# A change to a kernel

A Trainium2 kernel in raw Bass. Each change is traced through the code before it is run; then its result is given, and at the end why.

## The inputs

From the reference program:

~~~python
kernel_name = 'mk_flamingo_gated_d1_seqx_r4_95a286'
~~~

The reference program's inputs, by name, type and shape:

~~~text
x: float32 [8, 512, 256]
ctx_1024: float32 [8, 512, 256]
g_xattn: float32 [1]
g_ffn: float32 [1]
L0_xattn_Wq: float32 [256, 256]
L0_xattn_bq: float32 [256]
L0_xattn_Wk: float32 [256, 256]
L0_xattn_bk: float32 [256]
L0_xattn_Wv: float32 [256, 256]
L0_xattn_bv: float32 [256]
L0_xattn_Wo: float32 [256, 256]
L0_xattn_bo: float32 [256]
L0_ffn_clip_x: float32 [1]
L0_ffn_clip_down: float32 [1]
L0_ffn_w_gate: float32 [704, 256]
L0_ffn_w_up: float32 [704, 256]
L0_ffn_w_down: float32 [256, 704]
~~~

## The kernel

This version passes the check below. Parts that the changes do not touch are left out, as marked.

~~~python
from contextlib import ExitStack
import numpy as np
import concourse.bass as bass
from concourse import mybir
F32 = mybir.dt.float32
BF16 = mybir.dt.bfloat16
ALU = mybir.AluOpType
ACT = mybir.ActivationFunctionType
AX = mybir.AxisListType
B, S, D = 8, 512, 256
H, HD = 16, 16
INNER = 704
P = 128
NT = B * S // P
TPB = S // P
KC = D // P
HPU = 4
UPB = H // HPU
NU = B * UPB
TERMS_Q = (0, 0, 0, 1, 1, 2)
TERMS_K = (0, 1, 2, 0, 1, 0)
NTERM = len(TERMS_Q)
ROWS = NTERM * HD
MROWS = 2
EPS = 1e-5
QMAX = 127.0
MAGIC = 12582912.0
SCALE = HD ** -0.5
NI = INNER // P
REST = INNER - NI * P
NIC = NI + 1
NROW = 2 * NIC + KC * NIC * P // D
PAIRS = NT // 8
SLOTS = 2 * NI + 1
DMA = 16
def over_batches(eng, body, count, peel_last):
    body(0)
    with eng.Fori(1, count - 1 if peel_last else count) as b:
        body(b)
    if peel_last:
        body(count - 1)
def wait_if(eng, sem, value):
    if not isinstance(value, int) or value > 0:
        eng.wait_ge(sem, value)
def is_first(b):
    return isinstance(b, int) and b == 0
def beyond_second(b):
    return not isinstance(b, int) or b >= 2
def is_last(b):
    return isinstance(b, int) and b == B - 1
def build(nc, a, scratch, out_dram):
    top = ExitStack()
    with top:
        def sb(stack, name, shape, dt=F32):
            return stack.enter_context(nc.sbuf_tensor(name, shape, dt))
        def ps(stack, name, shape, dt=F32):
            return stack.enter_context(nc.psum_tensor(name, shape, dt))
        def sem(name):
            return top.enter_context(nc.semaphore(name))
        X = sb(top, "X", [P, NT, D])
        V = sb(top, "V", [P, NT, D])
# ... lines 62 to 72 left out
        wf = sb(top, "wf", [P, NROW, D])
# ... lines 74 to 79 left out
        WD = NROW - KC
        wgT = sb(top, "wgT", [P, KC, NIC * P], BF16)
        wuT = sb(top, "wuT", [P, KC, NIC * P], BF16)
# ... lines 83 to 85 left out
        LN_CONST = (0.5, 0.25, 1.0 / D, EPS, -0.5)
# ... lines 87 to 92 left out
        LN_STEPS = 9
# ... lines 94 to 114 left out
        def ln_power(eng, k, b):
            eng.wait_ge(ln_step[k], LN_STEPS * (b + 1))
            nc.gpsimd.tensor_tensor(rstd[:, bass.ds(TPB * b, TPB)], ln_tmp[k][7][:], ln_const[:, 4, :], ALU.pow).then_inc(ln_ready[k], 1)
# ... lines 118 to 127 left out
        NLOAD = 2 * NTERM * DMA
        def load_unit(sp, b, g, which=(0, 1)):
            both = ((k6[g], TERMS_K, 2), (q6[g], TERMS_Q, 0))
            for dst, terms, c0 in (both[w] for w in which):
                for t, n in enumerate(terms):
                    src = scratch[n, c0 + g // 2, (g % 2) * 64:(g % 2) * 64 + 64, bass.ds(b * S, S)]
                    sp.dma_start(dst[t * HD:(t + 1) * HD, :, :], src.rearrange("(h d) t -> d h t", d=HD)).then_inc(unit_in[g], DMA)
# ... lines 135 to 186 left out
        NSTORE = 3 * DMA
        def lag(b, i, n):
            return TPB * b + (i - n)
        def tiles(eng, step, lags):
            def body(b):
                for i in range(TPB):
                    step(TPB * b + i, i, False)
            over_batches(eng, body, B, False)
            for i in range(lags):
                step(NT + i, i, True)
        def behind(T, n):
            return not isinstance(T, int) or T >= n
        CONSTS = 6
        with nc.Block() as block:
# ... lines 201 to 204 left out
                def store(b, hf):
                    wait_if(sp, lo_ready, TPB * b + 2 * hf + 2)
                    for n in range(3):
                        sp.dma_start(scr_v[n, :, :, bass.ds(b * S + hf * 2 * P, 2 * P)], parts[hf][n][:]).then_inc(stored[hf], DMA)
                def body(b, unit=None):
                    for hf in range(2):
                        if not is_first(b):
                            sp.wait_ge(v_ready, TPB * (b - 1) + 2 * hf + 2)
                            sp.dma_start(ctx[hf][:], ctx_v[:, :, bass.ds(b * S + hf * 2 * P, 2 * P)]).then_inc(ctx_in[hf], DMA)
                            store(b - 1, hf)
                        if unit is not None:
                            load_unit(sp, 0, unit, (hf,))
                x_v = a["x"].rearrange("(t p) d -> p t d", p=P)
                def load_x(i, lo, hi):
                    sp.dma_start(X[:, lo:hi, :], x_v[:, lo:hi, :]).then_inc(x_in[i], DMA)
# ... lines 220 to 287 left out
                def body(b):
                    for i in range(TPB):
                        step(TPB * b + i, b, i, False)
# ... lines 291 to 297 left out
            def _(act):
                def step(T, b, i, tail):
# ... lines 300 to 311 left out
                    if behind(T, 1) and tail < 2:
# ... lines 313 to 316 left out
                        nc.scalar.activation(parts[j // 2][0][:, :, (j % 2) * P:(j % 2 + 1) * P],
                                             qkT_ps[j % 2][:].rearrange("p (c t) -> p c t", c=4), ACT.Copy).then_inc(hi_ready, 1)
                def body(b):
                    for i in range(TPB):
                        step(TPB * b + i, b, i, 0)
                act.wait_ge(gate_in, DMA)
                nc.scalar.activation(tanhg[:], gates[:, 0:2], ACT.Tanh).then_inc(tanh_ready, 1)
                nc.scalar.activation(clipe[:], gates[:, 2:4], ACT.Exp, scale=-1.0).then_inc(tanh_ready, 1)
                over_batches(act, body, B, False)
                step(NT, B, 0, 1)
                step(NT + 1, B, 1, 2)
            @block.vector
            def _(dve):
                def step(T, i, tail):
                    r = i % 2
                    if not tail:
                        if behind(T, 2):
                            dve.wait_ge(xT_ready, T - 1)
                        nc.vector.tensor_scalar(xn[r][:], X[:, bass.ds(T, 1), :].rearrange("p o d -> p (o d)"),
                                                mean[:, bass.ds(T, 1)], rstd[:, bass.ds(T, 1)], ALU.subtract, ALU.mult).then_inc(xn_ready, 1)
                    if behind(T, 1) and tail < 2:
                        j = (i - 1) % TPB
# ... lines 339 to 348 left out
                        nc.vector.tensor_tensor(rs_v[:, :, 0:hh], src[:, :, hh:HD], sin_v[:, :, 0:hh], ALU.mult)
                        nc.vector.tensor_tensor(rs_v[:, :, hh:HD], src[:, :, 0:hh], sin_v[:, :, hh:HD], ALU.mult).then_inc(rot_ready, 1)
                    if behind(T, 2):
                        j = (i - 2) % TPB
# ... lines 353 to 358 left out
                def statistics(b, i):
                    for t in (2 * i, 2 * i + 1):
                        nc.vector.bn_stats(stats[:, bass.ds(TPB * b + t, 1), :].rearrange("p o s -> p (o s)"),
                                           X[:, bass.ds(TPB * b + t, 1), :].rearrange("p o d -> p (o d)")).then_inc(stats_ready[0], 1)
                def body(b):
                    dve.wait_ge(ln_ready[0], b + 1)
                    for i in range(TPB):
                        step(TPB * b + i, i, 0)
                        if not is_last(b):
                            if i < 2:
                                statistics(b + 1, i)
                            if i == 2:
                                ln_moments(nc.vector, dve, 0, b + 1)
                            if i == 3 and not is_first(b):
                                nc.vector.tensor_reduce(wmax[:, bass.ds(2 * (b - 1), 2)], wf[:, bass.ds(2 * (b - 1), 2), :], op=ALU.max,
                                                        axis=AX.X, apply_absolute_value=True)
                        elif i < KC:
                            nc.vector.tensor_reduce(wmax[:, WD + i:WD + i + 1], wd[:, i, 0:INNER], op=ALU.max, axis=AX.X,
                                                    apply_absolute_value=True).then_inc(w_step, 1)
# ... lines 378 to 404 left out
                dve.wait_ge(tanh_ready, 2)
                nc.vector.tensor_scalar(clips[:], clipe[:], 1.0, QMAX, ALU.add, ALU.mult).then_inc(clip_step, 1)
                dve.wait_ge(clip_step, 1)
                nc.vector.reciprocal(clips[:], clips[:])
# ... lines 409 to 416 left out
            def _(pool):
                def step(T, i, tail):
                    if behind(T, 1) and tail < 2:
                        q = (i - 1) % 2
                        pool.wait_ge(rot_ready, T)
                        if behind(T, 3):
                            pool.wait_ge(qkT_ready, T - 2)
                        nc.gpsimd.tensor_tensor(qk[q][:], rc[q][:], rs[q][:], ALU.add).then_inc(roped, 1)
                    if behind(T, 2):
                        j = (i - 2) % TPB
                        pool.wait_ge(mid_ready, T - 1)
                        nc.gpsimd.tensor_tensor(parts[j // 2][2][:, :, (j % 2) * P:(j % 2 + 1) * P], r1[i % 2][:],
                                                parts[j // 2][1][:, :, (j % 2) * P:(j % 2 + 1) * P], ALU.subtract).then_inc(lo_ready, 1)
                def body(b):
                    for i in range(TPB):
                        step(TPB * b + i, i, 0)
                        if i == 2 and not is_last(b):
                            ln_power(pool, 0, b + 1)
                nc.gpsimd.memset(b_raw[:], 0.0).then_inc(b_zero, 1)
                for i, value in enumerate(LN_CONST):
                    nc.gpsimd.memset(ln_const[:, i, :], value).then_inc(ln_const_ready, 1)
                for m, value in ((ident, 0.0), (identb, 0.0), (onesf, 1.0), (onesb, 1.0)):
                    nc.gpsimd.memset(m[:], value).then_inc(const_ready, 1)
                pool.wait_ge(const_ready, 4)
                for m in (ident, identb):
# ... lines 442 to 502 left out
        def bank(i):
            return i % 3 if i < 15 else 1
        def wait_bank_read(eng, read, u, i):
            n = 16 * u + i
            back = {0: 4, 1: 2, 2: 4, 15: 2}.get(i, 3)
            if not isinstance(n, int) or n >= back:
                eng.wait_ge(read, n - back + 1)
        NWT = 5
        mx_bf = [m[:].bitcast(BF16).rearrange("p (n q) -> p n q", q=P) for m in mx_ps]
        tail_ps = [mx_ps[1][:], mx_ps[2][:]]
        def is_tail(b):
            return isinstance(b, int) and b == B
        with nc.Block() as block:
            @block.sync
            def _(sp):
                def max_rows(n, g):
                    sp.wait_ge(mrow_ready, n + 1)
                    for i in range(MROWS):
                        sp.dma_start(q6[g][ROWS + i:ROWS + i + 1, :, :].rearrange("o h (t p) -> o (h t) p", p=P),
                                     mrow[g % 2][i * HPU * TPB:(i + 1) * HPU * TPB, :]).then_inc(mrow_in[g], DMA)
                def body(b):
                    for g in range(UPB):
                        u = UPB * b + g
                        nb, ng = (b + 1, g - 1) if g else (b, 3)
                        if not (is_last(b) and g):
                            if not (is_first(b) and g == 0):
                                sp.wait_ge(st_ready, 16 * u)
                            load_unit(sp, nb, ng)
                        if not (is_last(b) and g == 3):
                            max_rows(u + 1, (g + 1) % UPB)
# ... lines 533 to 539 left out
                def max_taken(b, g):
                    pe.wait_ge(mrow_ready, UPB * b + g + 2)
                def scores(b, g, kt, h):
                    u, i = UPB * b + g, HPU * kt + h
                    wait_bank_read(pe, exp_done, u, i)
                    nc.tensor.matmul(st_ps[bank(i)][:], k6[g][:, h, kt * P:(kt + 1) * P], q6[g][:, h, :], start=True, stop=True).then_inc(st_ready, 1)
                def query_scores(b, g, h, qt):
                    i = TPB * h + qt
                    wait_bank_read(pe, mx_read, UPB * b + g, i)
                    nc.tensor.matmul(mx_ps[bank(i)][:], q6[g][0:ROWS, h, qt * P:(qt + 1) * P], k6[g][0:ROWS, h, :],
                                     start=True, stop=True).then_inc(mx_ready, 1)
                def weigh(b, g, kt):
                    u = UPB * b + g
                    pe.wait_ge(exp_done, 16 * u + HPU * (kt + 1))
                    if kt == 0:
                        pe.wait_ge(v_unit, u + 1)
                        if not (is_first(b) and g == 0):
                            pe.wait_ge(oT_ready, u)
                    for h in range(HPU):
                        last = nc.tensor.matmul(pv_ps[32 * h:32 * h + 32, :], v_u[g % 2][:, kt, h, :], prob[kt % 2][:, h, :],
                                                start=(kt == 0), stop=(kt == TPB - 1))
                    last.then_inc(pv_done, 1)
                def max_transpose(b, g):
                    u = UPB * b + g
                    pe.wait_ge(msplit_ready, u + 2)
                    if is_first(b) and g < 2:
                        wait_if(pe, mrow_ready, u + 1)
                    else:
                        pe.wait_ge(attn_ready, u - 1)
                    nc.tensor.transpose(misc_ps[0:2 * HPU * TPB, 0:P // 2].bitcast(BF16),
                                        msplit[(g + 1) % 2][:].rearrange("p n c -> p (n c)"), identb[:]).then_inc(maxT_ready, 1)
                jobs = [wfq[:, w * NIC + i, c * P:(c + 1) * P] for w in range(2) for c in range(KC) for i in range(NIC)]
                jobs += [wdq[:, c, i * P:(i + 1) * P] for i in range(NIC) for c in range(KC)]
                def weight_transpose(n):
                    pe.wait_ge(w_int, 1)
                    pe.wait_ge(mx_read, 16 * NU)
                    wait_if(pe, wT_kept, n - 1)
                    for i, src in enumerate(jobs[8 * n:8 * n + 8]):
                        last = nc.tensor.transpose(mx_bf[n % 2][:, i, :], src, identb[:])
                    last.then_inc(wT_ready, 1)
                def down_scales():
                    pe.wait_ge(diag_ready, KC)
                    pe.wait_ge(wT_kept, 4)
                    for c in range(KC):
                        last = nc.tensor.matmul(mx_ps[1][:, c * P:(c + 1) * P], onesf[:], diag[:, c, :], start=True, stop=True, skip_group_check=True)
                    last.then_inc(ds_ready, 1)
# ... lines 586 to 629 left out
                def body(b):
                    for g in range(UPB):
                        u = UPB * b + g
                        mb, mg = (b, g + 2) if g < 2 else (b + 1, g - 2)
                        ahead = not (is_last(b) and g >= 2)
                        if ahead:
                            pe.wait_ge(unit_in[mg], NLOAD * (mb + 1))
                        pe.wait_ge(mrow_in[g], MROWS * DMA * (b + 1))
                        for kt in range(TPB):
                            for h in range(HPU):
                                if h == HPU // 2:
                                    if kt:
                                        weigh(b, g, kt - 1)
                                    elif not (is_first(b) and g == 0):
                                        weigh(*((b, g - 1) if g else (b - 1, 3)), 3)
                                scores(b, g, kt, h)
                                if ahead:
                                    query_scores(mb, mg, kt, h)
                            if is_last(b) and g >= 2 and 4 * (g - 2) + kt < NWT:
                                weight_transpose(4 * (g - 2) + kt)
                            if is_last(b) and g == 3 and kt == 1:
                                down_scales()
                            if kt == 0 and not (is_last(b) and g == 3):
                                max_transpose(b, g)
                            if not is_first(b):
                                if kt == 1 and g >= 2:
                                    project(b, g - 2)
                                if kt in (1, 2) and g == 1:
                                    attn_transpose(b, kt - 1)
                            if kt == 3 and not (is_first(b) and g == 0):
                                out_transpose(b, g)
# ... lines 661 to 681 left out
            def _(act):
                def exps(b, g, kt, hs):
                    s = TPB * (UPB * b + g) + kt
                    for h in hs:
                        act.wait_ge(st_ready, HPU * s + h + 1)
                        if h == 0 and not (is_first(b) and g == 0 and kt < 2):
                            act.wait_ge(pv_done, s - 1)
                        nc.scalar.activation(prob[kt % 2][:, h, :], st_ps[bank(HPU * kt + h)][:], ACT.Exp, scale=SCALE).then_inc(exp_done, 1)
                def take_max(b, g):
                    act.wait_ge(maxT_ready, UPB * b + g + 2)
                    nc.scalar.activation(mrow[(g + 1) % 2][:], misc_ps[0:2 * HPU * TPB, 0:P // 2].bitcast(BF16), ACT.Copy).then_inc(mrow_ready, 1)
                def take_out(b, g):
                    u = UPB * b + g
                    act.wait_ge(pv_done, TPB * u)
                    if not (is_first(b) and g <= 1):
                        act.wait_ge(outT_ready, u - 1)
                    nc.scalar.activation(oT[:], pv_ps[:], ACT.Copy).then_inc(oT_ready, 1)
                def take_attn(b, hf):
                    act.wait_ge(atT_ready, 2 * (b - 1) + hf + 1)
                    src = mx_ps[0] if is_tail(b) and hf else misc_ps
                    nc.scalar.activation(attnT[:, hf].rearrange("p t c q -> p (t c q)"), src[:], ACT.Copy).then_inc(attnT_ready, 1)
                def body(b):
                    for g in range(UPB):
                        for kt in range(TPB):
                            if kt == 1 and not (is_first(b) and g == 0):
                                take_out(b, g)
                            exps(b, g, kt, (0, 1))
                            if kt == 1 and not (is_last(b) and g == 3):
                                take_max(b, g)
                            if kt >= 2 and g == 1 and not is_first(b):
                                take_attn(b, kt - 2)
                            exps(b, g, kt, (2, 3))
# ... lines 714 to 719 left out
            def _(dve):
                def maxima(b, g, h, qts):
                    for qt in qts:
                        n = 16 * (UPB * b + g) + 4 * h + qt
                        dve.wait_ge(mx_ready, n + 1)
                        nc.vector.tensor_reduce(negm[g % 2][:, h * TPB + qt:h * TPB + qt + 1], mx_ps[bank(TPB * h + qt)][:], op=ALU.max,
                                                axis=AX.X, negate=True).then_inc(mx_read, 1)
                def normalise(b, g):
                    n = UPB * b + g - 1
                    dve.wait_ge(outT_ready, n)
                    src = misc_ps[:].rearrange("p (t h e) -> p t h e", t=TPB, h=HPU)
                    nc.vector.reciprocal(recip[:], src[:, :, :, HD]).then_inc(recip_ready, 1)
                    dve.wait_ge(recip_ready, n)
                    og = (g - 2) % UPB
                    dst = attn[:, :, og * HPU * HD:(og + 1) * HPU * HD].rearrange("p t (h d) -> p t h d", d=HD)
                    nc.vector.tensor_tensor(dst, src[:, :, :, 0:HD], recip[:].unsqueeze(3).broadcast_to([P, TPB, HPU, HD]), ALU.mult)\
                        .then_inc(attn_ready, 1)
                def residual(b, hf):
                    dve.wait_ge(wo_ready, 2 * (b - 1) + hf + 1)
                    dve.wait_ge(xb_ready, b)
                    xt = X[:, bass.ds(TPB * (b - 1) + 2 * hf, 2), :]
                    src = tail_ps[hf] if is_tail(b) else misc_ps[:]
                    nc.vector.tensor_tensor(xt, src.rearrange("p (t d) -> p t d", t=2), xt, ALU.add).then_inc(x1_ready, 1)
                def x1_statistics(b, hf):
                    dve.wait_ge(x1_ready, 2 * (b - 1) + hf + 1)
                    for t in range(2):
                        T = TPB * (b - 1) + 2 * hf + t
                        nc.vector.bn_stats(stats[:, bass.ds(T, 1), :].rearrange("p o s -> p (o s)"),
                                           X[:, bass.ds(T, 1), :].rearrange("p o d -> p (o d)")).then_inc(stats_ready[1], 1)
                def x1_normalise(b):
                    dve.wait_ge(ln_ready[1], b + 1)
                    for t in range(TPB):
                        T = TPB * b + t
                        nc.vector.tensor_scalar(V[:, bass.ds(T, 1), :].rearrange("p o d -> p (o d)"), X[:, bass.ds(T, 1), :].rearrange("p o d -> p (o d)"),
                                                mean[:, bass.ds(T, 1)], rstd[:, bass.ds(T, 1)], ALU.subtract, ALU.mult).then_inc(xn_done, 1)
                def x1_largest(b):
                    dve.wait_ge(xn_done, TPB * (b + 1))
                    nc.vector.tensor_reduce(xmax[:, bass.ds(b, 1)], V[:, bass.ds(TPB * b, TPB), :], op=ALU.max, axis=AX.XY, apply_absolute_value=True)
                def body(b):
                    for g in range(UPB):
                        mb, mg = (b, g + 2) if g < 2 else (b + 1, g - 2)
                        ahead = not (is_last(b) and g >= 2)
                        for kt in range(TPB):
                            if ahead:
                                maxima(mb, mg, kt, (0, 1))
                            if kt == 0 and not (is_first(b) and g < 2):
                                normalise(b, g)
                            if kt == 2 and g >= 2 and not is_first(b):
                                residual(b, g - 2)
                            if ahead:
                                maxima(mb, mg, kt, (2, 3))
                            if kt == 3 and g >= 2 and not is_first(b):
                                x1_statistics(b, g - 2)
                            if g == 1 and kt == 2 and beyond_second(b):
                                x1_largest(b - 2)
                            if is_last(b) and g >= 2 and 4 * (g - 2) + kt < NWT:
                                keep_weights(4 * (g - 2) + kt)
                            if is_last(b) and g == 3 and kt == 1:
                                dve.wait_ge(ds_ready, 1)
                                nc.vector.tensor_scalar(dscale[:], mx_ps[1][:, 0:D], tanhg[:, 1:2], None, ALU.mult).then_inc(ds_read, 1)
                pieces = [(wgT[:].rearrange("p c (i q) -> p (c i) q", q=P), 0, 12), (wuT[:].rearrange("p c (i q) -> p (c i) q", q=P), 12, 24),
                          (wdT[:].rearrange("p i (c q) -> p (i c) q", q=P), 24, 36)]
                def keep_weights(n):
                    dve.wait_ge(wT_ready, n + 1)
                    for dst, lo, hi in pieces:
                        s0, s1 = max(lo, 8 * n), min(hi, 8 * n + 8)
                        if s0 < s1:
                            last = nc.vector.tensor_copy(dst[:, s0 - lo:s1 - lo, :], mx_bf[n % 2][:, s0 - 8 * n:s1 - 8 * n, :])
                    last.then_inc(wT_kept, 1)
                for c in range(KC):
                    nc.vector.tensor_scalar(bv_rep[:, c, :], onesf[:], bv_col[:, c:c + 1], None, ALU.mult).then_inc(bv_ready, 1)
                nc.vector.tensor_scalar(woT[:], wo_raw[:], tanhg[:, 0:1], None, ALU.mult).then_inc(bv_ready, 1)
                for h in range(HPU):
                    maxima(0, 0, h, range(TPB))
# ... lines 794 to 797 left out
                dve.wait_ge(bo_ready, 1)
                nc.vector.tensor_scalar(bo_b[:], bo_b[:], tanhg[:, 0:1], None, ALU.mult).then_inc(bo_ready, 1)
                for c in range(KC):
                    nc.vector.tensor_scalar(diag[:, c, :], ident[:], wscale[:, WD + c:WD + c + 1], None, ALU.mult).then_inc(diag_ready, 1)
                body(0)
                body(1)
# ... lines 804 to 816 left out
            def _(pool):
                for i in range(2):
                    nc.gpsimd.memset(v_u[i][:, :, :, HD:32], 0.0).then_inc(v_blank, 1)
                pool.wait_ge(v_blank, 2)
                for i in range(2):
                    nc.gpsimd.memset(v_u[i][:, :, :, HD:HD + 1], 1.0).then_inc(v_blank, 1)
                def split_max(b, g):
                    u = UPB * b + g
                    pool.wait_ge(mx_read, 16 * u + 16)
                    if not (is_first(b) and g < 2):
                        pool.wait_ge(maxT_ready, u - 1)
                    nc.gpsimd.tensor_tensor(msplit[g % 2][:, 0, :], negm[g % 2][:], onesf[:, 0:HPU * TPB], ALU.mult).then_inc(msplit_step, 1)
                    pool.wait_ge(msplit_step, u + 1)
                    nc.gpsimd.tensor_tensor(msplit[g % 2][:, 1, :], negm[g % 2][:], msplit[g % 2][:, 0, :], ALU.subtract).then_inc(msplit_ready, 1)
                def unit_values(b, g):
                    u = UPB * b + g
                    if not (is_first(b) and g < 2):
                        pool.wait_ge(pv_done, TPB * (u - 1))
                    src = V[:, bass.ds(TPB * b, TPB), g * HPU * HD:(g + 1) * HPU * HD].rearrange("p t (h d) -> p t h d", d=HD)
                    nc.gpsimd.tensor_copy(v_u[g % 2][:, :, :, 0:HD], src).then_inc(v_unit, 1)
                def body(b):
                    for g in range(UPB):
                        if not (is_last(b) and g == 3):
                            nb, ng = (b, g + 1) if g < 3 else (b + 1, 0)
                            split_max(nb, ng)
                            unit_values(nb, ng)
                        if g == 0 and beyond_second(b):
                            ln_moments(nc.gpsimd, pool, 1, b - 2)
                            ln_power(pool, 1, b - 2)
                            x1_normalise(b - 2)
                        if g == 2:
                            for t in range(TPB):
                                xt = X[:, bass.ds(TPB * b + t, 1), :].rearrange("p o d -> p (o d)")
                                last = nc.gpsimd.tensor_tensor(xt, xt, bo_b[:], ALU.add)
                            last.then_inc(xb_ready, 1)
                def x1_normalise(b):
                    pool.wait_ge(ln_ready[1], b + 1)
                    tiles = bass.ds(TPB * b, TPB)
                    m, s = (v[:, tiles].unsqueeze(2).broadcast_to([P, TPB, D]) for v in (mean, rstd))
                    nc.gpsimd.tensor_tensor(V[:, tiles, :], X[:, tiles, :], m, ALU.subtract).then_inc(xn_step, 1)
                    pool.wait_ge(xn_step, b + 1)
                    nc.gpsimd.tensor_tensor(V[:, tiles, :], V[:, tiles, :], s, ALU.mult).then_inc(xn_done, TPB)
                pool.wait_ge(v_blank, 4)
                unit_values(0, 0)
# ... lines 861 to 866 left out
                pool.wait_ge(w_step, KC + 2)
                nc.gpsimd.tensor_scalar(wfq[:], wf[:], -MAGIC, 1.0, ALU.add, ALU.mult).then_inc(w_int, 1)
                pool.wait_ge(bo_ready, 2)
                body(0)
                body(1)
                with pool.Fori(2, B - 1) as b:
                    body(b)
                body(B - 1)
                for b in (B - 2, B - 1):
                    ln_moments(nc.gpsimd, pool, 1, b)
                    ln_power(pool, 1, b)
        psB.close()
        stB.close()
        mid.close()
        hmax = sb(top, "hmax", [P, PAIRS * SLOTS])
        amax = sb(top, "amax", [P, 2])
        gmax = sb(top, "gmax", [P, 2])
        ascale = sb(top, "ascale", [P, 2])
        ainv = sb(top, "ainv", [P, 2])
        gscale = sb(top, "gscale", [P, 2 * NIC])
        hst = sb(top, "hst", [P, PAIRS * SLOTS, 512])
        stD = ExitStack()
        wf_flat = wf[:].rearrange("p r n -> p (r n)")
        sil = [wf_flat[:, 512 * i:512 * (i + 1)] for i in range(3)]
        upb = [wf_flat[:, 512 * (3 + i):512 * (4 + i)] for i in range(2)]
        xq = [sb(stD, f"xq{i}", [P, 4, D], BF16) for i in range(2)]
        xqT = [sb(stD, f"xqT{i}", [P, KC, 512], BF16) for i in range(2)]
        psD = ExitStack()
        g_ps = [ps(psD, f"g_ps{i}", [P, 512]) for i in range(3)]
        u_ps = [ps(psD, f"u_ps{i}", [P, 512]) for i in range(3)]
        xqT_ps = ps(psD, "xqT_ps", [P, KC, 512], BF16)
        amax_ready = sem("amax_ready")
        gmax_ready = sem("gmax_ready")
        ascale_step = sem("ascale_step")
        ascale_ready = sem("ascale_ready")
        xs_ready = sem("xs_ready")
        xr_ready = sem("xr_ready")
        xq_ready = sem("xq_ready")
        xqT_ready = sem("xqT_ready")
        xqT_kept = sem("xqT_kept")
        gu_ready = sem("gu_ready")
        sil_ready = sem("sil_ready")
        upb_ready = sem("upb_ready")
        hv_ready = sem("hv_ready")
        hg_ready = sem("hg_ready")
        hmax_ready = sem("hmax_ready")
        SLOT = [(0, c) for c in range(NI)] + [(None, NI)] + [(1, c) for c in range(NI)]
        BY_POOL = (1, 4, 7, 10)
        NPOOL = len(BY_POOL)
        NDVE = SLOTS - NPOOL
        def before(p, s, n):
            return (p, s - n) if s >= n else (p - 1, s - n + SLOTS)
        def ring_user(p, s):
            return before(p, s, 3 if s >= SLOTS % 3 else 2)
        def wait_product(eng, p, s):
            if s in BY_POOL:
                eng.wait_ge(hg_ready, NPOOL * p + BY_POOL.index(s) + 1)
            else:
                eng.wait_ge(hv_ready, NDVE * p + sum(t not in BY_POOL for t in range(s + 1)))
        def no_slot(p):
            return isinstance(p, int) and p < 0
        def over_pairs(eng, body, peel_last=False):
            body(0)
            with eng.Fori(1, PAIRS - 1 if peel_last else PAIRS) as p:
                body(p)
            if peel_last:
                body(PAIRS - 1)
        def last_pair(p):
            return isinstance(p, int) and p == PAIRS - 1
        with nc.Block() as block:
            @block.tensor
            def _(pe):
                def transpose_chunk(p, k):
                    n = 2 * p + k
                    pe.wait_ge(xq_ready, n + 1)
                    wait_if(pe, xqT_kept, n)
                    for kc in range(KC):
                        for t in range(4):
                            last = nc.tensor.transpose(xqT_ps[:, kc, t * P:(t + 1) * P], xq[k][:, t, kc * P:(kc + 1) * P], identb[:])
                    last.then_inc(xqT_ready, 1)
                def body(p):
                    for s, (ck, c) in enumerate(SLOT):
                        if s == 0:
                            pe.wait_ge(xqT_kept, 2 * p + 1)
                        if s == NI:
                            pe.wait_ge(xqT_kept, 2 * p + 2)
                        up, us = ring_user(p, s)
                        if not no_slot(up):
                            pe.wait_ge(sil_ready, SLOTS * up + us + 1)
                            if us in BY_POOL:
                                pe.wait_ge(upb_ready, NPOOL * up + BY_POOL.index(us) + 1)
                            else:
                                wait_product(pe, up, us)
                        r = s % 3
                        for dst, w in ((g_ps[r], wgT), (u_ps[r], wuT)):
                            if ck is None:
                                for k in range(2):
                                    lo = NI * P + k * REST
                                    for kc in range(KC):
                                        last = nc.tensor.matmul(dst[k * REST:(k + 1) * REST, :], w[:, kc, lo:lo + REST], xqT[k][:, kc, :],
                                                                start=(kc == 0), stop=(kc == KC - 1))
                            else:
                                for kc in range(KC):
                                    last = nc.tensor.matmul(dst[:], w[:, kc, c * P:(c + 1) * P], xqT[ck][:, kc, :],
                                                            start=(kc == 0), stop=(kc == KC - 1))
                        last.then_inc(gu_ready, 1)
                        if s == 1:
                            transpose_chunk(p, 1)
                        if s == 7 and not last_pair(p):
                            transpose_chunk(p + 1, 0)
                transpose_chunk(0, 0)
                over_pairs(pe, body, True)
            @block.scalar
            def _(act):
                def scale_chunk(p, k):
                    x = V[:, bass.ds(8 * p + 4 * k, 4), :]
                    nc.scalar.activation(x, x, ACT.Copy, bias=MAGIC, scale=ainv[:, 0:1]).then_inc(xs_ready, 1)
                def keep_chunk(p, k):
                    act.wait_ge(xqT_ready, 2 * p + k + 1)
                    nc.scalar.activation(xqT[k][:], xqT_ps[:], ACT.Copy).then_inc(xqT_kept, 1)
                def body(p):
                    for s, (ck, c) in enumerate(SLOT):
                        act.wait_ge(gu_ready, SLOTS * p + s + 1)
                        up, us = ring_user(p, s)
                        if not no_slot(up):
                            wait_product(act, up, us)
                        nc.scalar.activation(sil[s % 3], g_ps[s % 3][:], ACT.Silu, scale=gscale[:, c:c + 1]).then_inc(sil_ready, 1)
                        if s in BY_POOL:
                            j = BY_POOL.index(s)
                            if not (isinstance(p, int) and p == 0 and j < 2):
                                act.wait_ge(hg_ready, NPOOL * p + j - 1)
                            nc.scalar.activation(upb[j % 2], u_ps[s % 3][:], ACT.Copy, scale=gscale[:, NIC + c:NIC + c + 1]).then_inc(upb_ready, 1)
                        if s == 1:
                            keep_chunk(p, 1)
                        if not last_pair(p):
                            if s == 0:
                                scale_chunk(p + 1, 0)
                            if s == 6:
                                scale_chunk(p + 1, 1)
                            if s == 7:
                                keep_chunk(p + 1, 0)
                act.wait_ge(ascale_ready, 1)
                for k in range(2):
                    scale_chunk(0, k)
                keep_chunk(0, 0)
                over_pairs(act, body, True)
            @block.vector
            def _(dve):
                def clip_above(p, k):
                    n = 2 * p + k
                    dve.wait_ge(xs_ready, n + 1)
                    if not (isinstance(p, int) and p == 0):
                        dve.wait_ge(xqT_ready, n - 1)
                    nc.vector.tensor_scalar(xq[k][:], V[:, bass.ds(8 * p + 4 * k, 4), :], MAGIC, QMAX, ALU.subtract, ALU.min)\
                        .then_inc(xr_ready, 1)
                def clip_below(p, k):
                    dve.wait_ge(xr_ready, 2 * p + k + 1)
                    nc.vector.tensor_scalar(xq[k][:], xq[k][:], -QMAX - 1.0, None, ALU.max).then_inc(xq_ready, 1)
                def largest(p, s):
                    n = SLOTS * p + s
                    wait_product(dve, p, s)
                    nc.vector.tensor_reduce(hmax[:, bass.ds(n, 1)], hst[:, bass.ds(n, 1), :].rearrange("p o t -> p (o t)"), op=ALU.max,
                                            axis=AX.X, apply_absolute_value=True).then_inc(hmax_ready, 1)
                PREPARE = ((2, clip_above, 0), (3, clip_below, 0), (8, clip_above, 1), (9, clip_below, 1))
                def body(p):
                    for s, (ck, c) in enumerate(SLOT):
                        if s not in BY_POOL:
                            n = SLOTS * p + s
                            dve.wait_ge(sil_ready, n + 1)
                            nc.vector.scalar_tensor_tensor(hst[:, bass.ds(n, 1), :].rearrange("p o t -> p (o t)"), u_ps[s % 3][:],
                                                           gscale[:, NIC + c:NIC + c + 1], sil[s % 3], ALU.mult, ALU.mult).then_inc(hv_ready, 1)
                        if not last_pair(p):
                            for at, clip, k in PREPARE:
                                if s == at:
                                    clip(p + 1, k)
                        bp, bs = before(p, s, 3)
                        if not no_slot(bp):
                            largest(bp, bs)
                nc.vector.tensor_reduce(amax[:, 0:1], xmax[:], op=ALU.max, axis=AX.X).then_inc(amax_ready, 1)
                dve.wait_ge(gmax_ready, 1)
                nc.vector.tensor_scalar(ascale[:, 0:1], gmax[:, 0:1], clips[:, 0:1], None, ALU.mult).then_inc(ascale_step, 1)
                dve.wait_ge(ascale_step, 1)
                nc.vector.tensor_scalar(gscale[:], wscale[:, 0:2 * NIC], ascale[:, 0:1], None, ALU.mult)
                nc.vector.reciprocal(ainv[:, 0:1], ascale[:, 0:1]).then_inc(ascale_ready, 1)
                for k in range(2):
                    clip_above(0, k)
                    clip_below(0, k)
                over_pairs(dve, body, True)
                for s in range(SLOTS - 3, SLOTS):
                    largest(PAIRS - 1, s)
                dve.wait_ge(hmax_ready, PAIRS * SLOTS)
                nc.vector.tensor_reduce(amax[:, 1:2], hmax[:], op=ALU.max, axis=AX.X).then_inc(amax_ready, 1)
            @block.gpsimd
            def _(pool):
                def body(p):
                    for s in range(SLOTS):
                        if s in BY_POOL:
                            j = BY_POOL.index(s)
                            pool.wait_ge(upb_ready, NPOOL * p + j + 1)
                            nc.gpsimd.tensor_tensor(hst[:, bass.ds(SLOTS * p + s, 1), :].rearrange("p o t -> p (o t)"), upb[j % 2], sil[s % 3],
                                                    ALU.mult).then_inc(hg_ready, 1)
                pool.wait_ge(amax_ready, 1)
                nc.gpsimd.partition_all_reduce(gmax[:, 0:1], amax[:, 0:1], P, bass.bass_isa.ReduceOp.max).then_inc(gmax_ready, 1)
                over_pairs(pool, body, True)
                pool.wait_ge(amax_ready, 2)
                nc.gpsimd.partition_all_reduce(gmax[:, 1:2], amax[:, 1:2], P, bass.bass_isa.ReduceOp.max)
        psD.close()
        stD.close()
        stE = ExitStack()
        v_flat = V[:].rearrange("p t d -> p (t d)")
        hq_even = sb(stE, "hq_even", [P, SLOTS, 512], BF16)
        hq = [hq_even[:], v_flat[:, 2048:2048 + SLOTS * 256].bitcast(BF16).rearrange("p (s n) -> p s n", n=512)]
        y1 = [v_flat[:, 512 * i:512 * (i + 1)].rearrange("p (t d) -> p t d", t=2) for i in range(2)]
        y2 = [v_flat[:, 512 * (2 + i):512 * (3 + i)].rearrange("p (t d) -> p t d", t=2) for i in range(2)]
        psE = ExitStack()
        y_ps = [ps(psE, f"y_ps{i}", [P, 2, D]) for i in range(4)]
        e_step = sem("e_step")
        e_scaled = sem("e_scaled")
# ... lines 1085 to 1087 left out
        GROUPS = [(s, min(s + 2, SLOTS)) for s in range(0, SLOTS, 2)]
        NG = len(GROUPS)
        def group_of(s):
            return next(j for j, (lo, hi) in enumerate(GROUPS) if s < hi)
# ... lines 1092 to 1095 left out
        def over_pairs_2(eng, body):
            body(0, 0)
            body(1, 1)
            with eng.Fori(1, PAIRS // 2) as pp:
                for odd in range(2):
                    body(2 * pp + odd, odd)
        with nc.Block() as block:
            @block.vector
            def _(dve):
                nc.vector.tensor_scalar(ascale[:, 1:2], gmax[:, 1:2], clips[:, 1:2], None, ALU.mult).then_inc(e_step, 1)
                dve.wait_ge(e_step, 1)
                nc.vector.reciprocal(ainv[:, 1:2], ascale[:, 1:2]).then_inc(e_scaled, 1)
                nc.vector.tensor_scalar(dscale[:], dscale[:], ascale[:, 1:2], None, ALU.mult).then_inc(e_step, 1)
                dve.wait_ge(e_step, 2)
                def scale_out(p, m):
                    n = 4 * p + m
                    dve.wait_ge(y_ready, n + 1)
                    if not (isinstance(p, int) and p == 0 and m < 2):
                        dve.wait_ge(y2_ready, n - 1)
                    nc.vector.tensor_tensor(y1[m % 2], y_ps[m][:], dscale[:].unsqueeze(1).broadcast_to([P, 2, D]), ALU.mult).then_inc(y1_ready, 1)
                def clip_above(p, odd, j):
                    lo, hi = GROUPS[j]
                    dve.wait_ge(hs_ready, NG * p + j + 1)
                    if not (isinstance(p, int) and p < 2):
                        dve.wait_ge(y_ready, 4 * (p - 2) + (2 if hi <= NI else 4))
                    nc.vector.tensor_scalar(hq[odd][:, lo:hi, :], hst[:, bass.ds(SLOTS * p + lo, hi - lo), :], MAGIC, QMAX, ALU.subtract, ALU.min)\
                        .then_inc(hr_ready, 1)
                def clip_below(p, odd, j):
                    lo, hi = GROUPS[j]
                    dve.wait_ge(hr_ready, NG * p + j + 1)
                    nc.vector.tensor_scalar(hq[odd][:, lo:hi, :], hq[odd][:, lo:hi, :], -QMAX - 1.0, None, ALU.max).then_inc(hq_ready, 1)
                def body(p, odd):
                    first = isinstance(p, int) and p == 0
                    for j in range(NG):
                        clip_above(p, odd, j)
                        if j:
                            clip_below(p, odd, j - 1)
                        if not first and j < 2:
                            scale_out(p - 1, 2 + j)
                        if j >= NG - 2:
                            scale_out(p, j - (NG - 2))
                    clip_below(p, odd, NG - 1)
# ... lines 1138 to 1141 left out
            def _(act):
                def body(p):
                    for lo, hi in GROUPS:
                        h = hst[:, bass.ds(SLOTS * p + lo, hi - lo), :]
                        nc.scalar.activation(h, h, ACT.Copy, bias=MAGIC, scale=ainv[:, 1:2]).then_inc(hs_ready, 1)
                act.wait_ge(e_scaled, 1)
                over_pairs(act, body)
            @block.tensor
            def _(pe):
                def body(p, odd):
                    for k in range(2):
                        for m in range(2):
                            n = 4 * p + 2 * k + m
                            y = y_ps[2 * k + m]
                            if not (isinstance(p, int) and p == 0):
                                pe.wait_ge(y1_ready, n - 3)
                            for t in range(2):
                                at = (2 * m + t) * P
                                for c in range(NI):
                                    if m == 0 and t == 0:
                                        pe.wait_ge(hq_ready, NG * p + group_of(k * (NI + 1) + c) + 1)
                                    nc.tensor.matmul(y[:, t, :], hq[odd][:, k * (NI + 1) + c, at:at + P], wdT[:, c, :], start=(c == 0), stop=False,
                                                     skip_group_check=True)
                                lo = k * REST
                                if m == 0 and t == 0 and k == 0:
                                    pe.wait_ge(hq_ready, NG * p + group_of(NI) + 1)
                                last = nc.tensor.matmul(y[:, t, :], hq[odd][lo:lo + REST, NI, at:at + P], wdT[lo:lo + REST, NI, :],
                                                        start=False, stop=True, skip_group_check=True)
                            last.then_inc(y_ready, 1)
                over_pairs_2(pe, body)
            @block.gpsimd
            def _(pool):
                def add_residual(p, m):
                    n = 4 * p + m
                    pool.wait_ge(y1_ready, n + 1)
                    if not (isinstance(p, int) and p == 0 and m < 2):
                        pool.wait_ge(out_done[m % 2], DMA * (2 * p + m // 2))
                    nc.gpsimd.tensor_tensor(y2[m % 2], y1[m % 2], X[:, bass.ds(8 * p + 2 * m, 2), :], ALU.add).then_inc(y2_ready, 1)
                def body(p):
                    if not (isinstance(p, int) and p == 0):
                        for m in (2, 3):
                            add_residual(p - 1, m)
                    for m in (0, 1):
                        add_residual(p, m)
# ... lines 1186 to 1189 left out
            def _(sp):
                out_v = out_dram.rearrange("(t p) d -> p t d", p=P)
                def body(p):
                    for m in range(4):
                        sp.wait_ge(y2_ready, 4 * p + m + 1)
                        sp.dma_start(out_v[:, bass.ds(8 * p + 2 * m, 2), :], y2[m % 2]).then_inc(out_done[m % 2], DMA)
                over_pairs(sp, body)
                for i in range(2):
                    sp.wait_ge(out_done[i], 2 * PAIRS * DMA)
        psE.close()
        stE.close()
def rope_table():
    inv = (np.float32(1.0) / np.power(np.float32(10000.0), np.arange(0, HD, 2, dtype=np.float32) / np.float32(HD))).astype(np.float32)
    freq = np.arange(S, dtype=np.float32)[:, None] * inv[None, :]
    emb = np.concatenate([freq, freq], axis=-1)
    sign = np.concatenate([-np.ones(HD // 2), np.ones(HD // 2)]).astype(np.float32)
    return np.concatenate([np.cos(emb), np.sin(emb) * sign], axis=-1).astype(np.float32)
def kernel(x, ctx_1024, g_xattn, g_ffn, L0_xattn_Wq, L0_xattn_bq, L0_xattn_Wk, L0_xattn_bk, L0_xattn_Wv, L0_xattn_bv,
# ... lines 1208 to 1220 left out
    for name, value in flat.items():
        value = np.ascontiguousarray(value)
        arrays[f"in_{name}"] = value
        aps[name] = nc.dram_tensor(f"in_{name}", value.shape, mybir.dt.from_np(value.dtype), kind="ExternalInput").ap()
    scratch = nc.dram_tensor("qk_parts", (3, 4, P, B * S), BF16, kind="Internal").ap()
    out = nc.dram_tensor("out", (B * S, D), F32, kind="ExternalOutput").ap()
# ... lines 1227 to 1230 left out
~~~

## The check

Each version is built for the chip and then run in the instruction-level simulator with its race detector on. The run must end, and the outputs must be finite and agree with the reference within bounds. A version can fail by a data race, a semaphore race, a deadlock, NaN or inf, wrong values, a read of memory that it has not written, or a refusal by the build. The simulator fills memory that was never written with NaN and refuses most reads of bytes that still belong to an earlier tile.

## Change 1, to the kernel above

~~~diff
--- before.py
+++ after.py
@@ -911,7 +911,7 @@
         hg_ready = sem("hg_ready")
         hmax_ready = sem("hmax_ready")
         SLOT = [(0, c) for c in range(NI)] + [(None, NI)] + [(1, c) for c in range(NI)]
-        BY_POOL = (1, 4, 7, 10)
+        BY_POOL = (0, 2, 5, 8)
         NPOOL = len(BY_POOL)
         NDVE = SLOTS - NPOOL
         def before(p, s, n):
~~~

### Trace

1. The diff has one hunk: `BY_POOL = (1, 4, 7, 10)` becomes `(0, 2, 5, 8)`. NPOOL stays 4 and, with NI = 704 // 128 = 5 and SLOTS = 11, NDVE stays 7. It moves which slots the Pool multiplies (from `upb`, `sil`) and which DVE multiplies (from `u_ps`, `sil`). Touched: hg_ready, hv_ready, upb_ready, the rings `sil[s % 3]`, `g_ps`, `u_ps`, `upb[j % 2]`, and slots of `hst`.

2. Legality and shapes. Pool reads `upb` and `sil`, both SBUF views of `wf_flat`, and writes `hst` in SBUF; no PSUM operand reaches it. Slot 5 is the (None, 5) slot with 2 × REST = 128 rows, so all partitions are written before ACT copies u_ps. No shape changes.

3. Counts. For pair p, Pool increments hg_ready to 4p+1..4p+4 at slots 0, 2, 5, 8. DVE increments hv_ready to 7p+1..7p+7 at slots 1, 3, 4, 6, 7, 9, 10. `wait_product` derives its values from BY_POOL, so slot 8 gives 4p+4 and slot 10 gives 7p+7. Consistent.

4. The upb ring. ACT waits `hg_ready, NPOOL * p + j - 1` before writing upb[j % 2]. At p=1, j=0 that is 3: the earlier user of upb[0] is pair 0's j=2 (slot 5), count 3. At j=1 it is 4, slot 8. The ring is guarded.

5. The three-deep ring. Banks run 0,1,2,...,0,1 over 11 slots. For pair p, slot 0 follows slot 9 of p-1, slot 1 follows slot 10, and slot 2 follows slot 8. `ring_user` uses n = 2 for s < 2 and n = 3 otherwise, so it returns 9 for s=0, 10 for s=1, and for s=2 `before(p, 2, 3)` is slot 10. Slot 10 is not the true predecessor in bank 2. Does another wait cover slot 8?

6. PE side at (1,2). It overwrites g_ps[2], u_ps[2], read at (0,8) by ACT's Silu and upb copy. PE waits sil_ready ≥ 11, ACT's Silu of slot 10, later in ACT's queue than both reads. The Trainium skill states that ScalarE is strict FIFO, so this closes for PSUM.

7. ACT side at (1,2). It writes `sil[2]`; the reader at (0,8) is now Pool: `upb[j % 2], sil[s % 3]` with hg_ready reaching 4. `wait_product(act, 0, 10)` takes the DVE branch: hv_ready ≥ 7. It names no Pool count. In the old tuple slot 8 was DVE work, and the (1,0) wait on slot 9's hv_ready covered it.

8. Could an earlier ACT wait supply hg_ready ≥ 4? At (1,0), j=0 waits hg_ready ≥ 3, which is slot 5 only. At (1,0) and (1,1) the ring waits are hv_ready 6 and 7. The wait hg_ready ≥ 4 for j=1 stands at (1,2) but after the Silu write into sil[2]. So no direct wait precedes it.

9. Could DVE carry the order? DVE waits for slot 8's product in `largest(0, 8)`, called at (1,0). The hv_ready 7 increment comes from (0,10), followed by largest(0,7); neither waits for hg_ready 4. DVE's next hv_ready increment, 8 at (1,1), is waited on only later.

10. Could PE carry it? gu_ready at (1,2) follows PE waits on sil_ready 11, hv_ready 7 and `transpose_chunk(1, 1)`, whose xq_ready ≥ 4 comes from clip_below at DVE (0,9), before largest(0,8). ACT's keep_chunk(1,1) follows the same chain. No path contains Pool's fourth increment. The Silu write of sil[2] and Pool's read of sil[2] are unordered, and the same holds with p = 2 and 3.

11. Remaining places. Slots 5 and 8 wait on Pool's slots 2 and 5 within the pair, so sil[2] is guarded there. (p,3) waits on slot 0's hg_ready. Deadlock: Pool at slot s needs only upb_ready, which ACT issues before any wait on that product; DVE's `largest` trails by three slots. No cycle appears. The final three `largest` calls cover slots 8 to 10.

12. Weighing: one fault, an SBUF write-after-read hazard on sil[2] between ACT at (p,2) and Pool at (p-1,8), possibly benign in time since five ACT slots usually separate them, but with no semaphore path. Values would likely be right, so the race detector is expected to report first: a data race.

Verdict before the run: it fails with a data race (chance of passing: 7 in 100).

### Result

The version failed with a data race.

~~~text
RaceCondition: Single-core race (core 0)
WRITE(wf) without proper synchronization with prior op READ(wf) which is Pool instruction #339, but this WRITE is only synchronized with Pool instructions through #338.
Prior Instruction I-5829 :  PL TensorTensor wait:S[upb_ready]>=4 out=[dt.float32@hst_set+4096:[[22528, 128], [1, 512]]] in=[dt.float32@wf_set+2048:[[4608, 128], [1, 512]], dt.float32@wf_set+1024:[[4608, 128], [1, 512]]] op=AluOpType.mult  update:S[hg_ready]++1
Current Instruction I-5328 : ACT Activation wait:S[hv_ready]>=R[Activation_tmp_5314] out=[dt.float32@wf_set+1024:[[4608, 128], [1, 512]]] in=[dt.float32@g_ps2_set:[[512, 128], [1, 512]], 0, dt.float32@gscale_set+2:[[12, 128], [1, 1]], 0] func=ActivationFunctionType.Silu  update:S[sil_ready]++1
~~~

## Trying a fix

Steps 5 and 7 found it: I-5328 is ACT's Silu into `sil[2]` (`wf_set+1024`), I-5829 Pool's slot 8 product, whose `hg_ready` increment goes unawaited; ACT is synchronized through Pool #338, not #339. `ring_user` must return slot 8 for slot 2, a distance of 5.

~~~diff
--- before.py
+++ after.py
@@ -918,5 +918,5 @@
             return (p, s - n) if s >= n else (p - 1, s - n + SLOTS)
         def ring_user(p, s):
-            return before(p, s, 3 if s >= SLOTS % 3 else 2)
+            return before(p, s, 3 if s >= 3 else SLOTS % 3 + (3 if s >= SLOTS % 3 else 0))
         def wait_product(eng, p, s):
             if s in BY_POOL:
~~~

Slots 0, 1 and 2 now map to 9, 10 and 8 of the pair before. At slot 2 ACT waits for `hg_ready` 4p before its Silu, and PE for slot 8's Silu and `upb` copy. The dropped waits on slot 10 already stand at slot 1. Pool's slot 8 needs only `upb_ready`, issued earlier by ACT, so no cycle appears. The remaining risk is a hidden fault in the new split, and the other rings recount cleanly. Chance of passing: 94 in 100.

The patched version passed the check.

The run confirms that the race is gone and nothing hidden behind it shows; the patched version was not run on a chip. The patch cures the fault, keeps `(0, 2, 5, 8)`, and drops no wait that slot 1 does not already supply. One wording of the cause is too strong: slot 8's increment "goes unawaited". ACT does wait for it, through `NPOOL * p + j - 1` at j = 1, but only after the Silu.

## Why change 1 failed

The rule, from the Trainium skill's overview: engines run unsynchronized and are ordered only by semaphores. Before the change slot 8 was DVE work, count 6 on `hv_ready`, and ACT's wait at the next pair's slot 0 for slot 9's product, count 7, covered it. The wrong predecessor for slot 2 was therefore harmless. A chip has the same missing order, so `sil[2]` could be overwritten early there, though timing may usually hide it (not run).

The trace in hindsight. The forecast was right. Step 5 found the wrong predecessor, and step 7 decided the case by naming the lost DVE cover. Steps 8 to 10 ruled out the other paths. The message agrees with step 8: ACT was ordered behind Pool only through #338, the product of slot 5. The trace named no second fault, and the patched version, which changes only `ring_user`, passed without showing one.

To carry over. When slots of a shared ring move from one engine to another, recompute each slot's true last user across the loop edge, and check that this last use is ordered before the overwrite, by a wait that covers it directly or through a chain of waits; a wrong predecessor can have been covered by the in-order count of the engine that did the slot's work before the move.
